# A change to a kernel

A Trainium2 kernel in raw Bass. Each change is traced through the code before it is run; then its result is given, and at the end why.

## The inputs

From the reference program:

~~~python
kernel_name = 'mk_seq_preln_d1_jaxref_r8_ea6a46'
_drawn_inputs = setup_inputs
def setup_inputs(seed: int=0):
    np.random.seed(seed)
    _w = jnp.asarray
    def _L0_attn_setup():
        import jax, jax.numpy as jnp
        import numpy as np
        NQ, NKV, HD, SW = (32, 8, 64, 64)
        QM = NQ // NKV
        def _rope_tables(L):
            inv_freq = (1.0 / 1024.0) ** jnp.linspace(0.0, 1.0, HD // 4)
            inv_freq = jnp.concatenate([inv_freq, jnp.zeros(HD // 4)])
            theta = jnp.arange(L, dtype=jnp.float32)[:, None] * inv_freq[None, :]
            return (jnp.cos(theta), jnp.sin(theta))
        def _apply_rope(x, cos, sin):
            x1, x2 = jnp.split(x, 2, axis=-1)
            return jnp.concatenate([x1 * cos + x2 * sin, -x1 * sin + x2 * cos], axis=-1)
        key = jax.random.key(seed)
        k1, k2, k3 = jax.random.split(key, 3)
        B, L, D = (1, 256, 256)
        x = jax.random.normal(k1, (B, L, D), jnp.float32)
        W_qkv = jax.random.normal(k2, (D, (NQ + 2 * NKV) * HD), jnp.float32) * 0.02
        W_out = jax.random.normal(k3, (NQ * HD, D), jnp.float32) * 0.02
        s = jnp.zeros((1, NKV, QM), jnp.float32)
        return {'x': x, 'W_qkv': W_qkv, 'W_out': W_out, 's': s}
    _L0_attn_in = _L0_attn_setup()
    def _L0_ffn_setup():
        import math
        import jax, jax.numpy as jnp
        import numpy as np
        NUM_EXPERTS = 8
        TOP_K = 2
        CAP_FACTOR = 1.25
        D_MODEL = 256
        D_HIDDEN = 1024
        B, S = (4, 256)
        key = jax.random.key(seed)
        ks = jax.random.split(key, 6)
        x = jax.random.normal(ks[0], (B, S, D_MODEL), dtype=jnp.float32)
        gating_w = jax.random.normal(ks[1], (D_MODEL, NUM_EXPERTS), dtype=jnp.float32) * (1.0 / math.sqrt(D_MODEL))
        w1 = jax.random.normal(ks[2], (NUM_EXPERTS, D_MODEL, D_HIDDEN), dtype=jnp.float32) * (1.0 / math.sqrt(D_MODEL))
        b1 = jnp.zeros((NUM_EXPERTS, D_HIDDEN), dtype=jnp.float32)
        w2 = jax.random.normal(ks[3], (NUM_EXPERTS, D_HIDDEN, D_MODEL), dtype=jnp.float32) * (1.0 / math.sqrt(D_HIDDEN))
        b2 = jnp.zeros((NUM_EXPERTS, D_MODEL), dtype=jnp.float32)
        return {'x': x, 'gating_w': gating_w, 'w1': w1, 'b1': b1, 'w2': w2, 'b2': b2}
    _L0_ffn_in = _L0_ffn_setup()
    _d = {'L0_attn_x': _L0_attn_in['x'], 'L0_attn_W_qkv': _L0_attn_in['W_qkv'], 'L0_attn_W_out': _L0_attn_in['W_out'], 'L0_attn_s': _L0_attn_in['s'], 'L0_ffn_gating_w': _L0_ffn_in['gating_w'], 'L0_ffn_w1': _L0_ffn_in['w1'], 'L0_ffn_b1': _L0_ffn_in['b1'], 'L0_ffn_w2': _L0_ffn_in['w2'], 'L0_ffn_b2': _L0_ffn_in['b2']}
    _x0 = _d['L0_attn_x']
    _d['L0_attn_x'] = jax.random.normal(jax.random.fold_in(jax.random.key(seed), 1), (4, 512, 256), dtype=_x0.dtype)
    del _x0
    return _d
def setup_inputs(seed=0):
    import zlib
    import numpy as np
    out = dict(_drawn_inputs(seed))
    spreads = {'L0_attn_s': (0.0, 0.1), 'L0_ffn_b1': (0.0, 0.1), 'L0_ffn_b2': (0.0, 0.1)}
    factors = {}
    for name, (base, spread) in spreads.items():
        noise = np.random.default_rng([zlib.crc32(name.encode()), seed]).standard_normal(out[name].shape)
        drawn = base * np.exp(spread * noise) if base else spread * noise
        out[name] = jnp.asarray(drawn.astype(out[name].dtype))
    for name, factor in factors.items():
        out[name] = (out[name] * factor).astype(out[name].dtype)
    return out
~~~

## The kernel

This version passes the check below. Parts that the changes do not touch are left out, as marked.

~~~python
from contextlib import ExitStack
import concourse.bass as bass
from concourse import mybir
from concourse.alu_op_type import AluOpType as ALU
F32 = mybir.dt.float32
F32R = mybir.dt.float32r
U32 = mybir.dt.uint32
ACT = mybir.ActivationFunctionType
AX = mybir.AxisListType.X
P = 128
B, L, D = 4, 512, 256
T = B * L
TILES = T // P
TPB = L // P
KC = D // P
NKV, QM, HD = 8, 4, 64
NQ = NKV * QM
GROUPS = B * NKV
BAND = 64
GW = QM * HD + 2 * HD
RH = HD // 4
PAIRS = QM // 2
UNITS = QM * TPB
# ... lines 24 to 33 left out
BLK = 32
QUADS = P // BLK
# ... lines 36 to 46 stand in the diff
        def sb(name, shape, dt=F32, c=ctx):
            return c.enter_context(nc.sbuf_tensor(name, shape, dt))
        banks = [ctx.enter_context(nc.psum_tensor(f"bank{i}", [P, 512], F32)) for i in range(8)]
        FFN2 = banks[3:8]
        PV, SCORE, PROJ = banks[0:4], banks[4:7], banks[7]
# ... lines 52 to 57 left out
        SCORE_OF = [(1, 2), (0, 1), (2, 0), (1, 2), (0, 1), (2, 0), (1, 2), (1, 0)]
# ... lines 59 to 98 left out
        s_const = sem("s_const")
        s_x_in = [None] + [sem(f"s_x_in{b}") for b in range(1, B)]
# ... lines 101 to 106 stand in the diff
        s_recip_in = sem("s_recip_in")
        s_wo_in = [sem(f"s_wo_in{i}") for i in range(2)]
# ... lines 109 to 139 left out
        s_proj = sem("s_proj")
        s_proj_part = sem("s_proj_part")
# ... lines 142 to 147 stand in the diff
        s_scores = sem("s_scores")
        s_neg_max = sem("s_neg_max")
# ... lines 150 to 154 left out
        s_pv = sem("s_pv")
# ... lines 156 to 210 left out
        actx = ExitStack()
        w_raw = [sb(f"w_raw{i}", [P, KC, GW], c=actx) for i in range(2)]
        w_hi = [sb(f"w_hi{i}", [P, KC, GW], F32R, c=actx) for i in range(2)]
        w_lo = [sb(f"w_lo{i}", [P, KC, GW], F32R, c=actx) for i in range(2)]
        xcur = [sb(f"xcur{i}", [P, 2, KC, L], F32R, c=actx) for i in range(2)]
# ... lines 216 to 233 stand in the diff
        sink_exp = sb("sink_exp", [P, UNITS], c=actx)
        denom = sb("denom", [P, UNITS], c=actx)
        recip = sb("recip", [P, BLK], c=actx)
        recip_t = sb("recip_t", [P, BLK], c=actx)
        recip_wide = sb("recip_wide", [P, QUADS, 2 * P], c=actx)
# ... lines 239 to 245 stand in the diff
        w1_hi = sb("w1_hi", [P, KC, HID], F32R, c=mctx)
        sb("behind_w1_hi", [P, 512], c=mctx)
        w1_raw = sb("w1_raw", [P, KC, HID], c=mctx)
        w1_lo = sb("w1_lo", [P, KC, HID], F32R, c=mctx)
# ... lines 250 to 278 left out
        def later(n):
            return not isinstance(n, int) or n > 0
# ... lines 281 to 284 left out
        PROJ_AT = {-6: Q23}
# ... lines 286 to 292 stand in the diff
            at += blocks
        WARM_AT = (4, 6, 12, 14)
# ... lines 295 to 301 stand in the diff
            return 2 * (n // 8) + n % 2, n // 2 % TPB
        def all_periods(eng, step, route, ahead):
            for g in range(GROUPS + 1):
                done = g // NKV - 1
# ... lines 306 to 371 left out
        def count_bank(last):
# ... lines 373 to 378 stand in the diff
        @block.sync
        def _(sp):
            for t in range(TPB):
                sp.dma_start(x_sb[:, t, :], x_rows[:, t, :]).then_inc(s_tile_in[t], 16)
            QW, KW = NQ * HD, NKV * HD
            w_rows = w_qkv.rearrange("(c p) n -> p c n", p=P)
            def load_w(g, j):
                if later(g - 1):
                    sp.wait_ge(s_w_lo, g - 1)
                k = g % NKV
                sp.dma_start(w_raw[j][:, :, 0:QM * HD],
                             w_rows[:, :, bass.ds(k * (QM * HD), QM * HD)]).then_inc(s_w_in[j], 16)
                sp.dma_start(w_raw[j][:, :, QM * HD:QM * HD + HD],
                             w_rows[:, :, bass.ds(k * HD + QW, HD)]).then_inc(s_w_in[j], 16)
                sp.dma_start(w_raw[j][:, :, QM * HD + HD:GW],
                             w_rows[:, :, bass.ds(k * HD + (QW + KW), HD)]).then_inc(s_w_in[j], 16)
            def swap_halves(g, c):
                q = g * CHUNKS + c
                sp.wait_ge(s_chunk_out, q + 1)
                for base in (0,) if c == KV else (0, HD):
                    for to, of in ((0, HD // 2), (HD // 2, 0)):
# ... lines 400 to 407 stand in the diff
                    sp.wait_ge(s_v_in[(g - 1) % 2], ((g - 1) // 2 + 1) * (16 * QUADS))
                sp.dma_start(v_rows, v_next[:, :, :].rearrange("p t d -> p (t d)")).then_inc(s_v_out, 16)
            def v_in(g, j):
                sp.wait_ge(s_v_out, g * 16 + 16)
                if later(g - 1):
                    sp.wait_ge(s_pv, g - 1 + 1)
                for a in range(QUADS):
                    sp.dma_start(v_quads[j][a * BLK:(a + 1) * BLK, :, :],
                                 v_rows.rearrange("(c j) n -> j c n", j=BLK)).then_inc(s_v_in[j], 16)
# ... lines 417 to 421 left out
            def recip_spread(g):
# ... lines 423 to 425 left out
                for p in range(PAIRS):
                    sp.dma_start(recip_wide[p * HD:(p + 1) * HD, :, :].rearrange("p a (c i) -> p a c i", i=BLK),
                                 recip_rows.rearrange("(x a c) i -> x a c i", x=1, a=QUADS)[:, :, p * 8:p * 8 + 8, :]
                                 .broadcast_to([HD, QUADS, 8, BLK])).then_inc(s_recip_in, 16)
# ... lines 430 to 436 left out
            swap_halves(0, Q23)
# ... lines 438 to 443 stand in the diff
                             x_sb[:, b * TPB:(b + 1) * TPB, :]).then_inc(s_out_init, 16)
            for g in range(GROUPS - 1):
                if g > 0:
                    recip_out(g - 1)
# ... lines 448 to 459 stand in the diff
                return slot_rows[e * CAP:(e + 1) * CAP, :].rearrange("(p j) d -> p j d", j=SLOTT)
# ... lines 461 to 464 left out
            def weights_in(e):
# ... lines 466 to 469 left out
                sp.wait_ge(s_w2_lo, e)
# ... lines 471 to 477 stand in the diff
            sp.dma_start(slots[0][:, :, :], slot_rows_of(0)).then_inc(s_old_in, 16)
            recip_out(GROUPS - 1)
            recip_spread(GROUPS - 1)
# ... lines 481 to 494 left out
        def _(pool):
# ... lines 496 to 506 left out
            own(nc.gpsimd.memset(x2T[:, 0:KC + 1, :], 0.0))
            nc.gpsimd.memset(x2T[:, KC, 0:1].bitcast(U32), int(NOWHERE)).then_inc(s_const, 1)
            def split(g, j, half):
# ... lines 510 to 517 stand in the diff
                    for c in (KV, Q01, Q23):
                        nc.gpsimd.tensor_tensor(w_lo[j][:, :, chunk_cols(c)], w_raw[j][:, :, chunk_cols(c)],
                                                w_hi[j][:, :, chunk_cols(c)].bitcast(F32),
                                                ALU.subtract).then_inc(s_w_lo if c == Q23 else s_w_first, 1)
                else:
                    nc.gpsimd.tensor_tensor(w_lo[j][:, :, :], w_raw[j][:, :, :], w_hi[j][:, :, :].bitcast(F32),
                                            ALU.subtract).then_inc(s_w_lo, 1)
# ... lines 525 to 541 left out
            split(0, 0, 0)
            before_group = steps[0]
# ... lines 544 to 554 stand in the diff
                nc.gpsimd.tensor_tensor(swapped, swapped, rope_sb[rows, 1, :], ALU.mult).then_inc(s_pool, 1)
# ... lines 556 to 569 stand in the diff
                    nc.gpsimd.tensor_tensor(
                        sink_arg[:, :].rearrange("p (c t h) -> p c t h", c=PAIRS, h=2),
                        neg_max[j][:, :].rearrange("p (c t h) -> p c t h", c=PAIRS, h=2),
                        sink_neg[:, (g % NKV) * QM:(g % NKV + 1) * QM].rearrange("p (c h) -> p c h", h=2).unsqueeze(2)
                        .broadcast_to([P, PAIRS, TPB, 2]), ALU.subtract).then_inc(s_sink_arg, 1)
# ... lines 575 to 602 left out
            def pool_route(r, b, last):
                if r == ROOT_AT and not last:
                    root_of(b + 3, slice(0, TPB), rstd)
                    minus_product(norm_bias[:, :], mean_var[:, 0:TPB, 0], slice(0, TPB)).then_inc(s_rstd, 1)
                    pool.wait_ge(s_top, b * (2 * TPB) + 2 * TPB)
                    minus_product(neg_top[:, :], top_val[:, :, 0], slice(0, TPB)).then_inc(s_neg_top, 1)
                if r == TURN_X_LAST and last:
                    pool.wait_ge(s_residual, 2 * GROUPS)
# ... lines 611 to 618 left out
                for c in SCATTER_AT.get(r, ()):
                    if not last:
                        pool.wait_ge(s_recip_in, ((b + 1) * NKV + r // UNITS) * 32)
# ... lines 622 to 631 left out
            def w1_low_first():
                pool.wait_ge(s_w1_hi, 1)
                nc.gpsimd.tensor_tensor(w1_lo[:, :, :], w1_raw[:, :, :], w1_hi[:, :, :].bitcast(F32),
# ... lines 635 to 641 stand in the diff
                if m in LATE_ROOT_AT:
                    i = LATE_ROOT_AT[m]
# ... lines 644 to 666 left out
        def _(act):
# ... lines 668 to 672 left out
            def norm_hi(n):
                act.wait_ge(s_norm_turned, n + 1)
                if n // TPB > 1:
                    act.wait_ge(s_proj, (n // TPB - 1) * NKV * CHUNKS)
                nc.scalar.activation(xT_part(n, 0), norm_bank(n)[:, 0:D].rearrange("p (c q) -> p c q", c=KC),
                                     ACT.Copy).then_inc(s_xT_hi, 1)
# ... lines 679 to 685 stand in the diff
                nc.scalar.activation(chunk_sb[c][:, :].rearrange("p (c a i) -> p a c i", a=QUADS, i=BLK),
                                     chunk_bank(c, g)[:, :].rearrange("p (a c i) -> p a c i", a=QUADS, i=BLK),
                                     ACT.Copy).then_inc(s_chunk_out, 1)
            def v_copy(g):
                act.wait_ge(s_v_turned, g + 1)
                if g > 0:
# ... lines 692 to 697 stand in the diff
                if n == V_NEXT_AT:
                    v_copy(g)
                if 0 <= n < UNITS:
                    act.wait_ge(s_neg_max, g * UNITS + n + 1)
# ... lines 702 to 707 stand in the diff
                        act.wait_ge(s_residual, 2 * g - 1)
                    nc.scalar.activation(y_sb[1][:, 1, :], PV[3][:, 0:D], ACT.Copy).then_inc(s_y_first_out, 1)
                if n == Y_OUT_AT and g < GROUPS - 1:
                    act.wait_ge(s_y, 2 * g + 2 + 1)
                    nc.scalar.activation(y_sb[1][:, 0, :], PV[1][:, 0:D], ACT.Copy).then_inc(s_y_out, 1)
                    if later(g):
                        act.wait_ge(s_residual, 2 * g)
                    for second in range(2):
                        ins = nc.scalar.activation(y_sb[0][:, second, :], PV[2 * second][:, 0:D], ACT.Copy)
                    ins.then_inc(s_y_out, 1)
                if n == SINK_AT:
                    act.wait_ge(s_sink_arg, g + 1)
# ... lines 720 to 727 stand in the diff
            def taken(rows):
                return rows.rearrange("p (a c i) -> p a c i", a=QUADS, i=BLK)
# ... lines 730 to 741 stand in the diff
            for h in (0, HD):
                for to, of in ((h, h + HD // 2), (h + HD // 2, h)):
                    ins = nc.scalar.activation(spread(swap_sb[Q01][to:to + HD // 2, :]), taken(PROJ[of:of + HD // 2, :]),
                                               ACT.Copy)
# ... lines 746 to 761 left out
            def w1_split(e, kc):
                if kc == 0:
                    act.wait_ge(s_w1_in, e * 16 + 32)
                    if e == 0:
                        act.wait_ge(s_proj, GROUPS * CHUNKS)
                    if e > 0:
                        act.wait_ge(s_hidden, e * HC)
                ins = nc.scalar.activation(w1_hi[:, kc, :], w1_raw[:, kc, :], ACT.Copy)
                if kc == KC - 1:
                    ins.then_inc(s_w1_hi, 1)
            def w2_split(e, half):
# ... lines 773 to 779 stand in the diff
                ins = nc.scalar.activation(w2_hi[e % 2][:, rows, :], w2_raw[:, rows, :], ACT.Copy)
                if half == 1:
                    ins.then_inc(s_w2_hi, 1)
            def act_ahead(m):
                if m in W1_IN_AT:
                    kc = W1_IN_AT[m]
                    act.wait_ge(s_proj, (B - 1) * NKV * CHUNKS)
# ... lines 787 to 793 stand in the diff
                                  w2[0].rearrange("(c p) n -> p c n", p=P)[:, rows, :]).then_inc(s_w2_in, 16)
                if m == B1_AT:
                    act.wait_ge(s_b1_turned, 1)
                    nc.scalar.activation(b1_sb[:, :, :], PROJ[:, 0:E * HC].rearrange("p (e c) -> p e c", e=E),
                                         ACT.Copy).then_inc(s_b1, 1)
# ... lines 799 to 830 left out
            def act_route(r, b, last):
                if r == (X2T_LAST + 1 if last else STD_AT):
                    act.wait_ge(s_logits_t, b + 1)
                    nc.scalar.activation(x2T[:, 0, :], logits_bank(last)[:, 0:P], ACT.Copy).then_inc(s_logits_out, 1)
                    act.wait_ge(s_var, b + 4)
                    square_root(slice(0, TPB))
                    if last:
                        act.wait_ge(s_denom, GROUPS)
                        nc.scalar.activation(sink_exp[:, 0:1], identity[:, 0:1], ACT.Exp)
                if r in X2T_AT:
# ... lines 841 to 843 left out
                    nc.scalar.activation(x2T[:, half * 4:half * 4 + 4, :],
                                         turned_bank(half, last)[:, :].rearrange("p (c q) -> p c q", c=4),
                                         ACT.Copy).then_inc(s_x2T, 1)
# ... lines 847 to 904 left out
        def _(dve):
# ... lines 906 to 930 left out
            def normalise(n, t):
                nc.vector.tensor_scalar(xn2[:, n % TPB, 0:D], x_sb[:, n, :], mean_var[:, t, 0:1],
                                        rstd[:, t:t + 1], ALU.subtract, ALU.mult).then_inc(s_norm, 1)
            def norm_lo(n):
                dve.wait_ge(s_xT_hi, n + 1)
                nc.vector.tensor_tensor(xT_part(n, 1), norm_bank(n)[:, 0:D].rearrange("p (c q) -> p c q", c=KC),
                                        xT_part(n, 0).bitcast(F32), ALU.subtract).then_inc(s_xT_lo, 1)
            def dve_step(n, g, j):
                if 0 <= n < UNITS:
                    U = g * UNITS + n
                    h, t = head_tile(n)
                    dve.wait_ge(s_scores, U + 1)
                    nc.vector.tensor_tensor_reduce(
                        probs[(g * UNITS + n) % RING][:, :], SCORE[SCORE_OF[n // 2][n % 2]][:, :], mask[:, L - P - t * P:2 * L - P - t * P], -SCALE,
                        sink_neg[:, (g % NKV) * QM + h:(g % NKV) * QM + h + 1], ALU.add, ALU.min, neg_max[j][:, n:n + 1]).then_inc(s_neg_max, 1)
                u = n - 3
                if 0 <= u < UNITS and u % 2 == 0:
                    h, t = head_tile(u)
# ... lines 949 to 956 stand in the diff
                if n == RECIP_AT:
                    dve.wait_ge(s_denom, g + 1)
                    if later(g):
# ... lines 960 to 965 left out
                if n == HEADS_AT:
                    dve.wait_ge(s_pv, g + 1 + 1)
# ... lines 968 to 1000 left out
            nc.vector.tensor_scalar(mask_ge[:, :], mask[:, :], 0.0, MASKED, ALU.is_ge, ALU.mult).then_inc(s_mask, 1)
            def spread(rows):
                return rows.rearrange("p (c a i) -> p a c i", a=QUADS, i=BLK)
            def times_cos(c, rows):
                return nc.vector.tensor_tensor(spread(chunk_sb[c][rows, :]),
                                               chunk_bank(c)[rows, :].rearrange("p (a c i) -> p a c i", a=QUADS, i=BLK),
                                               spread(rope_sb[rows, 0, :]), ALU.mult).then_inc(s_turn, 1)
            def rotate_k():
                rows = slice(0, HD)
                dve.wait_ge(s_proj, KV + 1)
                dve.wait_ge(s_const, 2)
                for to, of in ((0, HD // 2), (HD // 2, 0)):
                    nc.vector.tensor_tensor(spread(swap_sb[KV][to:to + HD // 2, :]),
                                            PV[3][of:of + HD // 2, :].rearrange("p (a c i) -> p a c i", a=QUADS, i=BLK),
# ... lines 1015 to 1030 stand in the diff
            dve.wait_ge(s_sink, 1)
            def dve_route(r, b, last):
# ... lines 1033 to 1036 left out
                if r in STATS_AT and not last:
# ... lines 1038 to 1040 left out
                    dve.wait_ge(s_residual, b * (2 * NKV) + (2 * NKV - t % 2))
# ... lines 1042 to 1047 left out
                if r == CENTRE_AT:
                    dve.wait_ge(s_logits, b + 1)
                    dve.wait_ge(s_mean_part, b + 1)
                    nc.vector.tensor_tensor(logits[:, :, :], logits_bank(last)[:, P:2 * P].rearrange("p (t w) -> p t w", w=BLK)[:, :, 0:E],
                                            mean_part[:, :, :], ALU.subtract).then_inc(s_centred, 1)
# ... lines 1053 to 1160 left out
            def slots_split(e):
                for c in range(3):
                    n0, n1 = c * 512, min(KC * CAP, c * 512 + 512)
                    dve.wait_ge(s_slots_hi, e * 3 + (c + 1))
                    nc.vector.tensor_tensor(slots_lo[:, n0:n1], slot_bank(e, c)[:, 0:n1 - n0],
                                            slots_hi[:, n0:n1].bitcast(F32), ALU.subtract).then_inc(s_slots_lo, 1)
            def hidden_split(e):
                if later(e):
                    dve.wait_ge(s_expert, e * SLOTT)
                for c in range(HC):
# ... lines 1171 to 1174 left out
                    nc.vector.tensor_tensor(hidden_lo[:, c, :], hidden[c % 2][:, :],
                                            hidden_hi[:, c, :].bitcast(F32), ALU.subtract).then_inc(s_hidden_lo, 1)
# ... lines 1177 to 1187 left out
            def w1_low(e):
                dve.wait_ge(s_w1_hi, e + 1)
                nc.vector.tensor_tensor(w1_lo[:, :, :], w1_raw[:, :, :], w1_hi[:, :, :].bitcast(F32),
                                        ALU.subtract).then_inc(s_w1_lo, 1)
            def w2_low(e):
# ... lines 1193 to 1195 left out
                nc.vector.tensor_tensor(w2_lo[e % 2][:, :, :], w2_raw[:, :, :], w2_hi[e % 2][:, :, :].bitcast(F32),
                                        ALU.subtract).then_inc(s_w2_lo, 1)
# ... lines 1198 to 1209 left out
        def _(pe):
# ... lines 1211 to 1219 left out
            def pe_ahead(m):
                if m in LATE_TURN_AT:
                    pe.wait_ge(s_chunk_out, (m // UNITS + 1) * CHUNKS + Q01 + 1)
                    turn_norm(TPB + LATE_TURN_AT[m])
            def project(g, j, c):
                q = g * CHUNKS + c
                if g == 0:
                    pe.wait_ge(s_w_lo if c == Q23 else s_w_first, 1 if c == Q23 else c + 1)
# ... lines 1228 to 1230 left out
                for kc in range(KC):
                    for m, (part, w) in enumerate([(0, w_hi[j]), (1, w_hi[j]), (0, w_lo[j])]):
                        ins = nc.tensor.matmul(chunk_bank(c, g)[:, :], w[:, kc, chunk_cols(c)], xcur[g // NKV % 2][:, part, kc, :],
                                               start=(kc == 0 and m == 0), stop=(kc == KC - 1 and m == 2))
                ins.then_inc(s_proj, 1)
            def project_pair(g, j, second):
# ... lines 1237 to 1243 stand in the diff
                        pe.wait_ge(s_y_first_out, g - 2)
                for kc in range(KC):
                    for m, (part, w) in enumerate([(0, w_hi[j]), (1, w_hi[j]), (0, w_lo[j])]):
                        for p in range(2):
                            c, rows = (KV, Q01)[(p + second) % 2], slice(p * HD, (p + 1) * HD)
# ... lines 1249 to 1252 left out
                            if kc == KC - 1 and m == 2:
                                ins.then_inc((s_proj_part, s_proj)[second], 1)
            def turn_v(g):
                pe.wait_ge(s_chunk_out, g * CHUNKS + (Q01 if g > 0 else KV) + 1)
                if g % NKV == 3 and g > NKV:
                    pe.wait_ge(s_x2T, 2 * (g // NKV))
                if g % NKV == 4 and g > NKV:
                    pe.wait_ge(s_centred, g // NKV)
                if g % NKV == 5 and g > NKV:
                    pe.wait_ge(s_place, g // NKV)
# ... lines 1263 to 1282 left out
            def pe_step(n, g, j):
                if 0 <= n < UNITS and n % 2 == 0:
# ... lines 1285 to 1300 stand in the diff
                        pe.wait_ge(s_b1_in, 16)
                        nc.tensor.transpose(PROJ[:, 0:E * HC], b1_rows[:, :],
                                            identity[0:E * HC, 0:E * HC]).then_inc(s_b1_turned, 1)
                        pe.wait_ge(s_old_in, 16)
                        for bank in (2, 1, 0):
                            pe.wait_ge(s_neg_max, GROUPS * UNITS - bank)
                            old_rows(bank)
                    if PV_AT[n][0] == 0:
# ... lines 1309 to 1312 left out
                        if g + 2 < GROUPS:
                            pe.wait_ge(s_chunk_out, (g + 2) * CHUNKS + KV + 1)
                    for blk in PV_AT[n]:
                        c, d = divmod(blk, TPB)
                        for a in range(QUADS):
                            rows = slice(a * BLK, (a + 1) * BLK)
# ... lines 1319 to 1325 stand in the diff
                if g == 0 and n in WARM_AT:
# ... lines 1327 to 1332 left out
                if n in Y_AT:
                    half = Y_AT[n]
                    pe.wait_ge(s_heads, 2 * g + (half if g == GROUPS - 1 else 1) + 1 + 1)
                    if g < NKV and half == 0:
                        pe.wait_ge(s_wo_in[g % 2], (g // 2 + 1) * (16 * PAIRS))
# ... lines 1338 to 1344 left out
                    else:
                        if half == 1:
                            pe.wait_ge(s_y_part, 2 * g + 2)
                        for second in (half, 1 - half):
                            for h in range(2):
                                for p in range(PAIRS):
                                    a, rows = 2 * second + (p + half) % 2, slice(p * HD, (p + 1) * HD)
# ... lines 1352 to 1378 left out
            def pe_route(r, b, last):
# ... lines 1380 to 1394 left out
                if r in TURN_X_AT:
                    half = TURN_X_AT[r]
                    if last:
                        pe.wait_ge(s_heads, 2 * GROUPS + 1)
# ... lines 1399 to 1511 left out
def kernel(**inputs):
# ... lines 1513 to 1517 left out
    for name in _INS:
        a = np.ascontiguousarray(inputs[name])
        arrays[f"in_{name}"] = a
        args.append(nc.dram_tensor(f"in_{name}", a.shape, F32, kind="ExternalInput").ap())
    arrays["rope"] = rope_tables()
    args.append(nc.dram_tensor("rope", arrays["rope"].shape, F32, kind="ExternalInput").ap())
    args.append(nc.dram_tensor("out", (B, L, D), F32, kind="ExternalOutput").ap())
# ... lines 1525 to 1527 left out
~~~

## The check

Each version is built for the chip and then run in the instruction-level simulator with its race detector on. The run must end, and the outputs must be finite and agree with the reference within bounds. A version can fail by a data race, a semaphore race, a deadlock, NaN or inf, wrong values, a read of memory that it has not written, or a refusal by the build. The simulator fills memory that was never written with NaN and refuses most reads of bytes that still belong to an earlier tile.

## Change 1, to the kernel above

~~~diff
--- before.py
+++ after.py
@@ -36,11 +36,13 @@
 BLOCKS = L // BLK
 KV, Q01, Q23 = 0, 1, 2
 CHUNKS = 3
+SLOTS = 3
 def moe_layer(nc, x, w_qkv, w_out, sink, gate_w, w1, b1, w2, b2, rope, out):
     ctx = ExitStack()
     with ctx:
         slot_rows = nc.dram_tensor("slot_rows", (E * CAP, ROW), F32, kind="Internal").ap()
         v_rows = nc.dram_tensor("v_rows", (P, TPB * HD), F32, kind="Internal").ap()
+        w_parts = nc.dram_tensor("w_parts", (NKV, 2, P, KC * GW), F32, kind="Internal").ap()
         recip_rows = nc.dram_tensor("recip_rows", (P, BLK), F32, kind="Internal").ap()
         def sem(name):
             return ctx.enter_context(nc.semaphore(name))
@@ -101,6 +103,8 @@
         s_w_in = [sem(f"s_w_in{i}") for i in range(2)]
         s_w_hi = sem("s_w_hi")
         s_w_lo = sem("s_w_lo")
+        s_w_kept = sem("s_w_kept")
+        s_w_again = [sem(f"s_w_again{i}") for i in range(2)]
         s_v_out = sem("s_v_out")
         s_v_in = [sem(f"s_v_in{i}") for i in range(2)]
         s_recip_out = sem("s_recip_out")
@@ -142,6 +146,8 @@
         s_chunk_out = sem("s_chunk_out")
         s_swapped = [sem(f"s_swapped{i}") for i in range(CHUNKS)]
         s_rot = sem("s_rot")
+        s_qk_hi = sem("s_qk_hi")
+        s_qk_lo = sem("s_qk_lo")
         s_k_twice = sem("s_k_twice")
         s_v_turned = sem("s_v_turned")
         s_v_next = sem("s_v_next")
@@ -216,18 +222,18 @@
         chunk_sb = [sb(f"chunk_sb{i}", [P, L], c=actx) for i in range(CHUNKS)]
         swap_sb = [sb(f"swap_sb{i}", [P, L], c=actx) for i in range(CHUNKS)]
         rope_sb = sb("rope_sb", [P, 2, L], c=actx)
-        qk_st = [sb("qk_st0", [P, PAIRS + 1, L], c=actx)]
+        qk = [sb("qk0", [P, 2, PAIRS + 1, L], F32R, c=actx)]
         wo_sb = sb("wo_sb", [P, NKV * 2, D], c=actx)
         MASK_W = 2 * L - P
         mask = sb("mask", [P, MASK_W], c=actx)
         sink_neg = sb("sink_neg", [P, NQ], c=actx)
         y_sb = [sb(f"y_sb{i}", [P, 2, D], c=actx) for i in range(2)]
         v_next = sb("v_next", [P, TPB, HD], c=actx)
-        qk_st.append(sb("qk_st1", [P, PAIRS + 1, L], c=actx))
+        qk.append(sb("qk1", [P, 2, PAIRS + 1, L], F32R, c=actx))
         v_quads = [sb(f"v_quads{i}", [P, TPB, TPB * HD], c=actx) for i in range(2)]
         probs_ring = sb("probs_ring", [P, RING, L], c=actx)
         probs = [probs_ring[:, i, :] for i in range(RING)]
-        probs_t = [sb(f"probs_t{i}", [P, BLOCKS, UNITS * BLK], c=actx) for i in range(2)]
+        probs_t = sb("probs_t", [P, SLOTS, BLOCKS, 2 * P], c=actx)
         neg_max = [sb(f"neg_max{i}", [P, UNITS], c=actx) for i in range(2)]
         sums = [sb(f"sums{i}", [P, UNITS], c=actx) for i in range(2)]
         sink_arg = sb("sink_arg", [P, UNITS], c=actx)
@@ -239,7 +245,8 @@
         heads_sb = sb("heads_sb", [P, QUADS, 2 * P], c=actx)
         ones, before = recip_wide[:, 0, 0:P], heads_sb[:, 0, 0:P]
         xn1 = v_next[:, :, :].rearrange("p t d -> p (t d)")
-        mask_ge = probs_t[1][:, 0:2, :].rearrange("p b q -> p (b q)")[:, 0:MASK_W]
+        qk_first = probs_t[:, SLOTS - 1, 0:2 * PAIRS + 2, :].rearrange("p (c s) q -> p c (s q)", s=2)
+        mask_ge = probs_t[:, SLOTS - 1, 8:12, :].rearrange("p b q -> p (b q)")[:, 0:MASK_W]
         actx.close()
         mctx = ExitStack()
         w2_raw = sb("w2_raw", [P, HC, D], c=mctx)
@@ -286,7 +293,8 @@
         CHUNK_OUT_AT = {-15: KV, -13: Q01, -5: Q23}
         TURN_V_AT, V_NEXT_AT = -8, -7
         ROT_AT = {2: Q23, -12: KV, -11: Q01}
-        SPLIT_AT, SECOND_SPLIT_AT = -15, -10
+        QK_HI_AT, QK_LO_AT = {3: Q23, -9: KV, -6: Q01}, {3: Q23, -10: KV, -6: Q01}
+        W_HI_AT, SPLIT_AT, SECOND_SPLIT_AT = -7, -3, -10
         PV_AT, at = {}, 0
         for n, blocks in [(20, 5), (22, 5), (24, 6)]:
             PV_AT[n] = range(at, at + blocks)
@@ -295,7 +303,7 @@
         SINK_AT, DENOM_AT, RECIP_AT = 15, 16, 17
         HEADS_AT = 25
         Y_AT = {28: 0, 30: 1}
-        Y_FIRST_OUT_AT, Y_OUT_AT, RESIDUAL_AT = 30, 31, 38
+        Y_FIRST_OUT_AT, Y_OUT_AT, RESIDUAL_AT = 30, 31, 43
         ODD_ORDER = (1, 0)
         LAST_RESIDUAL_AT = {29: 0, 31: 1}
         def head_tile(n):
@@ -373,6 +381,14 @@
             return PV[3] if last else PROJ
         def slot_bank(e, c):
             return SCORE[c] if e == 0 else banks[c]
+        def qk_rows(c):
+            return slice(0, HD) if c == KV else slice(0, P)
+        def qk_part(g, c, part):
+            return qk[g % 2][qk_rows(c), part, PAIRS if c == KV else c - Q01, :]
+        def pair_slot(g, pair):
+            return (g * PAIRS + pair) % SLOTS
+        def rotated(q):
+            return q - CHUNKS + 1
         def chunk_cols(c):
             return slice(QM * HD, GW) if c == KV else slice((c - Q01) * P, (c - Q01) * P + P)
         block = ctx.enter_context(nc.Block())
@@ -400,8 +416,18 @@
                         sp.dma_start(swap_sb[c][base + to:base + to + RH, :],
                                      chunk_sb[c][base + of:base + of + RH, :]).then_inc(s_swapped[c], 16)
             def k_twice(g, j):
-                sp.wait_ge(s_rot, g * CHUNKS + 1)
-                sp.dma_start(qk_st[j][HD:P, PAIRS, :], qk_st[j][0:HD, PAIRS, :]).then_inc(s_k_twice, 16)
+                sp.wait_ge(s_qk_lo, rotated(g * CHUNKS + KV))
+                sp.dma_start(qk[j][HD:P, :, PAIRS, :].bitcast(F32), qk[j][0:HD, :, PAIRS, :].bitcast(F32)).then_inc(s_k_twice, 16)
+            def keep_w(g, j):
+                sp.wait_ge(s_w_lo, g + 1)
+                for part, w in enumerate((w_hi, w_lo)):
+                    sp.dma_start(w_parts[g, part], w[j][:, :, :].rearrange("p c n -> p (c n)").bitcast(F32)).then_inc(s_w_kept, 16)
+            def load_w_again(g, j):
+                sp.wait_ge(s_w_kept, NKV * 32)
+                sp.wait_ge(s_proj, (g - 1) * CHUNKS)
+                for part, w in enumerate((w_hi, w_lo)):
+                    sp.dma_start(w[j][:, :, :].rearrange("p c n -> p (c n)").bitcast(F32), w_parts[g % NKV, part]
+                                 ).then_inc(s_w_again[j], 16)
             def v_out(g):
                 sp.wait_ge(s_v_next, g + 1)
                 if g > 0:
@@ -438,6 +464,7 @@
             v_out(0)
             v_in(0, 0)
             load_w(2, 0)
+            keep_w(0, 0)
             def out_init(b):
                 sp.wait_ge(s_residual, (b + 1) * 2 * NKV)
                 sp.dma_start(out_rows[:, b * TPB:(b + 1) * TPB, :],
@@ -448,12 +475,16 @@
                     recip_spread(g - 1)
                 swap_halves(g + 1, KV)
                 swap_halves(g + 1, Q01)
-                k_twice(g + 1, (g + 1) % 2)
-                if g + 3 < GROUPS:
+                if g + 1 < NKV:
+                    keep_w(g + 1, (g + 1) % 2)
+                if g + 3 < NKV:
                     load_w(g + 3, (g + 3) % 2)
                 v_out(g + 1)
                 v_in(g + 1, (g + 1) % 2)
                 swap_halves(g + 1, Q23)
+                if NKV <= g + 3 < GROUPS:
+                    load_w_again(g + 3, (g + 3) % 2)
+                k_twice(g + 1, (g + 1) % 2)
                 if g % NKV == 1 and g > NKV:
                     out_init(g // NKV - 1)
             def slot_rows_of(e):
@@ -471,7 +502,6 @@
                 sp.dma_start(w2_raw[:, :, :], w2[e].rearrange("(c p) n -> p c n", p=P)).then_inc(s_w2_in, 16)
             recip_out(GROUPS - 2)
             recip_spread(GROUPS - 2)
-            sp.wait_ge(s_rot, GROUPS * CHUNKS)
             sp.wait_ge(s_scores, (GROUPS - 1) * UNITS)
             sp.dma_start(b1_rows[:, :], b1.rearrange("e (c p) -> (e c) p", p=P)).then_inc(s_b1_in, 16)
             sp.wait_ge(s_scattered, (B - 1) * (16 * TPB * TOPK))
@@ -510,8 +540,7 @@
                 pool.wait_ge(s_w_in[j], half * 48 + 48)
                 if later(g - 1):
                     pool.wait_ge(s_proj, (g - 1) * CHUNKS)
-                if g > 1:
-                    nc.gpsimd.tensor_copy(w_hi[j][:, :, :], w_raw[j][:, :, :]).then_inc(s_w_hi, 1)
+                    pool.wait_ge(s_w_kept, (g - 1) * 32)
                 pool.wait_ge(s_w_hi, g + 1)
                 if g == 0:
                     pool.wait_ge(s_norm, TPB)
@@ -544,11 +573,9 @@
             ROT_STEPS = 2
             def rotate(g, j, c):
                 q = g * CHUNKS + c
-                rows = slice(0, HD) if c == KV else slice(0, P)
+                rows = qk_rows(c)
                 pool.wait_ge(s_chunk_out, q + 1)
                 pool.wait_ge(s_swapped[c], g * 32 if c == KV else g * 64 if c == Q01 else (g + 1) * 64)
-                if c == KV and g > 1:
-                    pool.wait_ge(s_scores, (g - 1) * UNITS)
                 straight, swapped = chunk_sb[c][rows, :], swap_sb[c][rows, :]
                 base = before_group + (q - Q23) * ROT_STEPS
                 nc.gpsimd.tensor_tensor(straight, straight, rope_sb[rows, 0, :], ALU.mult).then_inc(s_pool, 1)
@@ -556,14 +583,20 @@
                 pool.wait_ge(s_pool, base + 2)
                 if q == Q23:
                     pool.wait_ge(s_rot, Q23)
-                nc.gpsimd.tensor_tensor(qk_st[j][rows, PAIRS if c == KV else c - Q01, :], straight, swapped,
+                nc.gpsimd.tensor_tensor(qk_first[:, c - Q01, :] if g == 0 else straight, straight, swapped,
                                         ALU.add).then_inc(s_rot, 1)
+            def qk_low(g, c):
+                pool.wait_ge(s_qk_hi, rotated(g * CHUNKS + c))
+                nc.gpsimd.tensor_tensor(qk_part(g, c, 1), chunk_sb[c][qk_rows(c), :], qk_part(g, c, 0).bitcast(F32),
+                                        ALU.subtract).then_inc(s_qk_lo, 1)
             pool.wait_ge(s_small_in, 16)
             def pool_step(n, g, j):
                 if n in ROT_AT and (g > 0 or ROT_AT[n] == Q23):
                     c = ROT_AT[n]
                     rotate(g, j, c)
-                if n == (SECOND_SPLIT_AT if g == 1 else SPLIT_AT) and 0 < g < GROUPS - 1:
+                if n in QK_LO_AT and g > 0:
+                    qk_low(g, QK_LO_AT[n])
+                if n == (SECOND_SPLIT_AT if g == 1 else SPLIT_AT) and 0 < g < NKV - 1:
                     split(g + 1, 1 - j, (g + 1) // 2)
                 if n == SINK_AT:
                     pool.wait_ge(s_neg_max, g * UNITS + UNITS)
@@ -635,7 +668,6 @@
                                         ALU.subtract).then_inc(s_w1_lo, 1)
             def w2_low_first():
                 pool.wait_ge(s_w2_hi, 1)
-                pool.wait_ge(s_rot, GROUPS * CHUNKS)
                 nc.gpsimd.tensor_tensor(w2_lo[0][:, :, :], w2_raw[:, :, :], w2_hi[0][:, :, :].bitcast(F32),
                                         ALU.subtract).then_inc(s_w2_lo, 1)
             def pool_ahead(m):
@@ -679,7 +711,9 @@
             def chunk_out(g, c):
                 q = g * CHUNKS + c
                 act.wait_ge(s_proj, q + 1 if g == 0 or c == Q23 else g * CHUNKS + 2)
-                if g > 0:
+                if g > 1:
+                    act.wait_ge(s_qk_lo, rotated(q - CHUNKS))
+                elif g == 1:
                     act.wait_ge(s_rot, q - CHUNKS + 1)
                 if c == Q23 and g > 0:
                     act.wait_ge(s_v_turned, g + 1)
@@ -692,6 +726,11 @@
                     act.wait_ge(s_v_out, g * 16)
                 nc.scalar.activation(v_next[:, :, :], turned_v_bank(g)[:, 0:TPB * HD].rearrange("p (c d) -> p c d", d=HD),
                                      ACT.Copy).then_inc(s_v_next, 1)
+            def qk_high(g, c):
+                act.wait_ge(s_rot, g * CHUNKS + c + 1)
+                if g > 1:
+                    act.wait_ge(s_scores, (g - 1) * UNITS)
+                nc.scalar.activation(qk_part(g, c, 0), chunk_sb[c][qk_rows(c), :], ACT.Copy).then_inc(s_qk_hi, 1)
             def act_step(n, g, j):
                 if n in CHUNK_OUT_AT:
                     chunk_out(g, CHUNK_OUT_AT[n])
@@ -702,6 +741,10 @@
                     nc.scalar.activation(probs[(g * UNITS + n) % RING][:, :], probs[(g * UNITS + n) % RING][:, :], ACT.Exp,
                                          bias=neg_max[j][:, n:n + 1], scale=-1.0,
                                          accum_out=sums[j][:, n:n + 1]).then_inc(s_probs, 1)
+                if n in QK_HI_AT and g > 0:
+                    qk_high(g, QK_HI_AT[n])
+                if n == (SECOND_SPLIT_AT if g == 1 else W_HI_AT) and 0 < g < NKV - 1:
+                    w_high(1 - j, (g + 1) // 2, g + 1)
                 if n == Y_FIRST_OUT_AT and g < GROUPS - 1:
                     act.wait_ge(s_y_high, 2 * g + 2)
                     if later(g):
@@ -720,8 +763,11 @@
                     if later(g):
                         act.wait_ge(s_denom, g)
                     nc.scalar.activation(sink_exp[:, :], sink_arg[:, :], ACT.Exp).then_inc(s_sink_exp, 1)
-            def w_high(j):
-                act.wait_ge(s_w_in[j], 48)
+            def w_high(j, half, g):
+                act.wait_ge(s_w_in[j], half * 48 + 48)
+                if later(g - 1):
+                    act.wait_ge(s_proj, (g - 1) * CHUNKS)
+                    act.wait_ge(s_w_kept, (g - 1) * 32)
                 nc.scalar.activation(w_hi[j][:, :, :], w_raw[j][:, :, :], ACT.Copy).then_inc(s_w_hi, 1)
             def spread(rows):
                 return rows.rearrange("p (c a i) -> p a c i", a=QUADS, i=BLK)
@@ -730,12 +776,12 @@
             act.wait_ge(s_ln, 2 * TPB)
             act.wait_ge(s_eps, 1)
             nc.scalar.activation(std[:, 0:TPB], mean_var[:, 0:TPB, 1], ACT.Sqrt, bias=eps_col[:, 0:1]).then_inc(s_std, 1)
-            w_high(0)
+            w_high(0, 0, 0)
             act.wait_ge(s_const, 2)
             nc.scalar.activation(sink_exp[:, 0:1], identity[:, 0:1], ACT.Exp)
             for n in range(TPB):
                 norm_hi(n)
-            w_high(1)
+            w_high(1, 0, 1)
             act.wait_ge(s_proj, KV + 1)
             nc.scalar.activation(spread(chunk_sb[KV][HD:P, :]), taken(PV[3][HD:P, :]), ACT.Copy).then_inc(s_chunk_out, 1)
             act.wait_ge(s_proj, Q01 + 1)
@@ -773,7 +819,7 @@
                 if half == 0:
                     act.wait_ge(s_w2_in, e * 16 + 32)
                     if e == 0:
-                        act.wait_ge(s_rot, GROUPS * CHUNKS)
+                        act.wait_ge(s_qk_lo, rotated(GROUPS * CHUNKS - 1))
                     if e > 1:
                         act.wait_ge(s_expert, (e - 1) * SLOTT)
                 rows = slice(half * (HC // 2), (half + 1) * (HC // 2))
@@ -787,7 +833,7 @@
                     act.dma_start(w1_raw[:, kc, :], w1[0, kc * P:(kc + 1) * P, :]).then_inc(s_w1_in, 16)
                 if m in W2_IN_AT:
                     rows = slice(W2_IN_AT[m] * (HC // 2), (W2_IN_AT[m] + 1) * (HC // 2))
-                    act.wait_ge(s_w_lo, GROUPS)
+                    act.wait_ge(s_w_lo, NKV)
                     if W2_IN_AT[m] == 1:
                         act.wait_ge(s_proj, (GROUPS - 1) * CHUNKS)
                     act.dma_start(w2_raw[:, rows, :],
@@ -949,8 +995,10 @@
                     dve.wait_ge(s_probs, g * UNITS + u + 2)
                     if u == 0 and later(g - 1):
                         dve.wait_ge(s_pv, g - 1 + 1)
+                    if u == UNITS // 2 and later(g):
+                        dve.wait_ge(s_pv, g + 1)
                     nc.vector.transpose(
-                        probs_t[j][:, :, (h // 2) * (2 * P):(h // 2 + 1) * (2 * P)]
+                        probs_t[:, pair_slot(g, h // 2), :, :]
                         .rearrange("p b (h q) -> p h b q", h=2)[:, :, :, t * BLK:(t + 1) * BLK],
                         probs_ring[:, (g * UNITS + u) % RING:(g * UNITS + u) % RING + 2, :].rearrange("p h (b k) -> p h b k", k=BLK)
                         ).then_inc(s_turned, 1)
@@ -1015,16 +1063,16 @@
                                             spread(rope_sb[of:of + HD // 2, 1, :]), ALU.mult).then_inc(s_turn, 1)
                 times_cos(KV, rows)
                 dve.wait_ge(s_turn, 3)
-                nc.vector.tensor_tensor(qk_st[0][HD:P, PAIRS, :], chunk_sb[KV][rows, :], swap_sb[KV][rows, :],
+                nc.vector.tensor_tensor(qk_first[HD:P, PAIRS, :], chunk_sb[KV][rows, :], swap_sb[KV][rows, :],
                                         ALU.subtract).then_inc(s_k_twice, 16)
-                nc.vector.tensor_tensor(qk_st[0][rows, PAIRS, :], chunk_sb[KV][rows, :], swap_sb[KV][rows, :],
+                nc.vector.tensor_tensor(qk_first[rows, PAIRS, :], chunk_sb[KV][rows, :], swap_sb[KV][rows, :],
                                         ALU.subtract).then_inc(s_rot, 1)
             def rotate_q():
                 dve.wait_ge(s_chunk_out, Q01 + 1)
                 times_cos(Q01, slice(0, P))
                 nc.vector.tensor_tensor(swap_sb[Q01][:, :], swap_sb[Q01][:, :], rope_sb[:, 1, :], ALU.mult).then_inc(s_turn, 1)
                 dve.wait_ge(s_turn, 5)
-                nc.vector.tensor_tensor(qk_st[0][:, 0, :], chunk_sb[Q01][:, :], swap_sb[Q01][:, :],
+                nc.vector.tensor_tensor(qk_first[:, 0, :], chunk_sb[Q01][:, :], swap_sb[Q01][:, :],
                                         ALU.add).then_inc(s_rot, 1)
             dve.wait_ge(s_sink_in, 16)
             nc.vector.tensor_scalar(sink_neg[:, :], sink_all, -1.0, None, ALU.mult).then_inc(s_sink, 1)
@@ -1237,7 +1285,10 @@
                 if second:
                     pe.wait_ge(s_proj_part, g * 2)
                 else:
-                    pe.wait_ge(s_w_lo, g + 1)
+                    if g < NKV:
+                        pe.wait_ge(s_w_lo, g + 1)
+                    else:
+                        pe.wait_ge(s_w_again[j], ((g - NKV) // 2 + 1) * 32)
                     pe.wait_ge(s_xT_lo, (g // NKV + 1) * TPB)
                     pe.wait_ge(s_chunk_out, g * CHUNKS)
                     if g > 2:
@@ -1285,16 +1336,31 @@
                     h, t = head_tile(n)
                     U = g * UNITS + n
                     if n == 0:
-                        pe.wait_ge(s_rot, g * CHUNKS + Q01 + 1)
+                        if g == 0:
+                            pe.wait_ge(s_rot, Q01 + 1)
+                        else:
+                            pe.wait_ge(s_qk_lo, rotated(g * CHUNKS + Q01))
                         pe.wait_ge(s_k_twice, g * 16 + 16)
                     if n == UNITS // 2:
-                        pe.wait_ge(s_rot, g * CHUNKS + Q23 + 1)
+                        if g == 0:
+                            pe.wait_ge(s_rot, Q23 + 1)
+                        else:
+                            pe.wait_ge(s_qk_lo, rotated(g * CHUNKS + Q23))
                     if later(U - 1):
                         pe.wait_ge(s_neg_max, U - 1)
-                    for hh in range(2):
-                        half = slice(hh * HD, (hh + 1) * HD)
-                        nc.tensor.matmul(SCORE[SCORE_OF[n // 2][hh]][:, :], qk_st[j][half, h // 2, t * P:(t + 1) * P],
-                                         qk_st[j][half, PAIRS, :], start=True, stop=True).then_inc(s_scores, 1)
+                    halves = [slice(hh * HD, (hh + 1) * HD) for hh in range(2)]
+                    outs = [SCORE[SCORE_OF[n // 2][hh]][:, :] for hh in range(2)]
+                    if g == 0:
+                        for half, out_bank in zip(halves, outs):
+                            nc.tensor.matmul(out_bank, qk_first[half, h // 2, t * P:(t + 1) * P],
+                                             qk_first[half, PAIRS, :], start=True, stop=True).then_inc(s_scores, 1)
+                    else:
+                        for m, (q_part, k_part) in enumerate([(0, 0), (1, 0), (0, 1)]):
+                            for half, out_bank in zip(halves, outs):
+                                ins = nc.tensor.matmul(out_bank, qk[j][half, q_part, h // 2, t * P:(t + 1) * P],
+                                                       qk[j][half, k_part, PAIRS, :], start=(m == 0), stop=(m == 2))
+                                if m == 2:
+                                    ins.then_inc(s_scores, 1)
                 if n in PV_AT:
                     if PV_AT[n][0] == 0 and g == GROUPS - 1:
                         pe.wait_ge(s_chunk_out, GROUPS * CHUNKS)
@@ -1319,7 +1385,7 @@
                             for p in range(PAIRS):
                                 ins = nc.tensor.matmul(PV[a][p * HD:(p + 1) * HD, 0:2 * P],
                                                        v_quads[j][rows, d, c * HD:(c + 1) * HD],
-                                                       probs_t[j][rows, blk, p * 2 * P:(p + 1) * 2 * P],
+                                                       probs_t[rows, pair_slot(g, p), blk, :],
                                                        start=(blk == 0), stop=(blk == BLOCKS - 1))
                     if blk == BLOCKS - 1:
                         ins.then_inc(s_pv, 1)
~~~

### Trace

1. The hunks in order:
   - `SLOTS = 3`; the DRAM tensor `w_parts` (8 groups × 2 parts).
   - New semaphores `s_w_kept`, `s_w_again[2]`, `s_qk_hi`, `s_qk_lo`.
   - `qk_st` (F32) becomes `qk` (F32R, two parts). `probs_t` becomes one tensor of 3 slots; `qk_first` and `mask_ge` are views of slot 2.
   - Step tables `QK_HI_AT`, `QK_LO_AT`, `W_HI_AT`, `SPLIT_AT`; `RESIDUAL_AT` goes from 38 to 43.
   - Helpers `qk_part`, `pair_slot`, `rotated`.
   - SP: `k_twice` waits on `s_qk_lo`; `keep_w` and `load_w_again` are added; the loop is reordered; one `s_rot` wait is dropped.
   - Pool: the `w_hi` copy leaves, a `s_w_kept` wait comes, `rotate` writes `chunk_sb`, `qk_low` is added.
   - ACT: `chunk_out` waits on `s_qk_lo`, `qk_high` is added, `w_high` now covers later groups; tail waits change.
   - DVE: the transposes use slots, with one added `s_pv` wait; group 0 rotates into `qk_first`.
   - PE: later projections wait on `s_w_again`; scores become three F32R matmuls; PV reads slots.

2. Space. Each `qk` is 2·3·512·4 = 12288 bytes per partition against 6144, so the pair adds 12288. `probs_t` falls from 2·16·512·4 = 65536 to 3·16·256·4 = 49152. The net is −4096 bytes, so space closes. `qk_first` takes blocks 0 to 5 (6·256 = 1536 = 3·512) and `mask_ge` takes 8 to 11 (1024 ≥ 896), without overlap.

3. Rotation counts. `rotated(q) = q - 2`: group 1 KV (q = 3) waits for 1, Q01 for 2, Q23 for 3. `qk_low` runs for `g > 0` only. Taking group g+1's step −16 as period g's step 0, Pool does Q23 of g at 3, KV of g+1 at 6 and Q01 at 10, so the increments follow q. ACT gives Q23 at 3, KV at 7 and Q01 at 10, in the same order. The middle trip g = 16: KV waits for 48−2 = 46 and 15·3 = 45 came before it. Last: q = 95 waits for 93 = 31·3.

4. Can `qk[g % 2]` be overwritten under a score matmul? `qk_high` has `act.wait_ge(s_scores, (g - 1) * UNITS)` for g > 1. For g = 3 that is 32, the scores of groups 0 and 1; `qk[1]` was last read by group 1. `qk_low` waits for `s_qk_hi`, and `k_twice` waits for `s_qk_lo`, so both inherit that order. Only the third matmul increments, one per bank, so a group still adds 16. The two accumulation groups interleave in different banks, each with its own start. The Trainium skill's PSUM page makes the zero region one bank × the quadrants written, so one start cannot clear the other's bits.

5. Slots. Group g pair 0 is slot 2g mod 3, previously used by index 2g−3, pair 1 of g−2. Pair 1 is index 2g+1, previously 2g−2, pair 0 of g−1. `HEADS_AT` waits `s_pv` at g+2 for group g, so the count after group k is k+2. At u = 0 the wait is g (group g−2 done); at u = 8 it is g+1 (group g−1 done). Both match. PV of g−1 ends at its step 24, step 8 of period g; unit 8 is transposed at step 11, so PE can get there. Slot 2 is first written by group 1 at u = 0; DVE has by then consumed every group 0 score through `s_scores`, so `qk_first` is free.

6. `w_hi` and `w_lo` storage. `keep_w(g, j)` has `sp.wait_ge(s_w_lo, g + 1)` and then two DMAs, each `.then_inc(s_w_kept, 16)`, so 32 per group. Calls: `keep_w(0, 0)` before the loop, then `if g + 1 < NKV: keep_w(g + 1, ...)`, that is trips g = 0 to 6 for groups 1 to 7. The full total is 8·32 = 256.

7. Are the low-count waits sound? `w_high` for group 2 waits `s_w_kept` ≥ 32 before overwriting `w_hi[0]`. ACT issues it at step −10. `keep_w(1, 1)` needs `s_chunk_out` ≥ 5, which ACT gives at −13, and `s_w_lo` ≥ 2. Neither waits for group 0's copies to land. So four DMAs may be in flight on one semaphore while 32 is awaited. The DMA page of the Trainium skill says that two DMAs in flight sharing a semaphore can fill each other's count. This remains a possible semaphore race (and a possible overwrite under a DMA read), depending on whether both transfers are in flight together.

8. When is `load_w_again` first called? The condition is `NKV <= g + 3 < GROUPS` with NKV = 8, so the first trip is g = 5, for group 8 in slot 0. It begins with `sp.wait_ge(s_w_kept, NKV * 32)`, which is 256.
   Increments issued by SP before that point:
   - `keep_w(0)` before the loop: 32.
   - Trip 0: `keep_w(1)`, total 64.
   - Trip 3: `keep_w(4)`, total 160.
   - Trip 5: `keep_w(6)`, total 224.
   `keep_w(7, 1)` is issued in trip g = 6, by the same sync stream, after trip 5's wait. `s_w_kept` is new in this diff and only `keep_w` increments it.

9. Could another engine supply the missing 32? Pool's `split` and ACT's `w_high` only wait on `s_w_kept`. No clear or other increment is in the diff. SP therefore stops at 224 < 256 on every schedule, whatever the timing of the copies.

10. What follows from the stop: in trip 5, `k_twice(6, 0)` stands after the blocked `load_w_again(8, 0)`. PE at group 6, n = 0 waits `s_k_twice` ≥ 6·16+16 = 112 and only 96 has come. Scores of group 6 never issue, then DVE waits for `s_scores`, ACT for `s_neg_max`, and all engines stand still. Nothing in the chain can release SP.

11. Remaining places. `s_w_again[j]` counts ((g−8)//2+1)·32 = 32 for groups 8 and 9 and 64 for 10 and 11, right for two DMAs per group. `act.wait_ge(s_w_lo, NKV)` = 8 matches one `s_w_lo` per group for eight groups. `RESIDUAL_AT` 43 depends on a loop range that is left out.

12. Weighing. The stall of step 8 is certain: SP waits for 256 in trip 5 while the last 32 come from its own trip 6. The shared count of step 7 sits earlier in the run but depends on overlap and on how strictly shared DMA counts are judged. The forecast is a deadlock around group 6, with a semaphore race on `s_w_kept` as the alternative report.

Verdict before the run: it deadlocks (chance of passing: 2 in 100).

### Result

The version failed with a semaphore race.

~~~text
SemaphoreRace: Activation (I-2915) waits for semaphore $108 s_w_kept >= 32, which can be met by SP (I-83) (incremented it to 16), SP (I-84) (incremented it to 32) and also by SP (I-94) (incremented it to 48), SP (I-95) (incremented it to 64): on hardware the wait may pass after either.
~~~

## Trying a fix

Step 7 found this: the 16 and 32 come from SP's `keep_w(0, 0)`, the 48 and 64 from `keep_w(1, 1)`, against Activation's wait for 32. A semaphore per slot separates them. Step 8's unreachable 256 is mended too: slot j needs only its own four groups, 128.

~~~diff
--- before.py
+++ after.py
@@ -104,5 +104,5 @@
         s_w_hi = sem("s_w_hi")
         s_w_lo = sem("s_w_lo")
-        s_w_kept = sem("s_w_kept")
+        s_w_kept = [sem(f"s_w_kept{i}") for i in range(2)]
         s_w_again = [sem(f"s_w_again{i}") for i in range(2)]
         s_v_out = sem("s_v_out")
@@ -422,7 +422,7 @@
                 sp.wait_ge(s_w_lo, g + 1)
                 for part, w in enumerate((w_hi, w_lo)):
-                    sp.dma_start(w_parts[g, part], w[j][:, :, :].rearrange("p c n -> p (c n)").bitcast(F32)).then_inc(s_w_kept, 16)
+                    sp.dma_start(w_parts[g, part], w[j][:, :, :].rearrange("p c n -> p (c n)").bitcast(F32)).then_inc(s_w_kept[j], 16)
             def load_w_again(g, j):
-                sp.wait_ge(s_w_kept, NKV * 32)
+                sp.wait_ge(s_w_kept[j], NKV // 2 * 32)
                 sp.wait_ge(s_proj, (g - 1) * CHUNKS)
                 for part, w in enumerate((w_hi, w_lo)):
@@ -541,5 +541,5 @@
                 if later(g - 1):
                     pool.wait_ge(s_proj, (g - 1) * CHUNKS)
-                    pool.wait_ge(s_w_kept, (g - 1) * 32)
+                    pool.wait_ge(s_w_kept[j], half * 32)
                 pool.wait_ge(s_w_hi, g + 1)
                 if g == 0:
@@ -768,5 +768,5 @@
                 if later(g - 1):
                     act.wait_ge(s_proj, (g - 1) * CHUNKS)
-                    act.wait_ge(s_w_kept, (g - 1) * 32)
+                    act.wait_ge(s_w_kept[j], half * 32)
                 nc.scalar.activation(w_hi[j][:, :, :], w_raw[j][:, :, :], ACT.Copy).then_inc(s_w_hi, 1)
             def spread(rows):
~~~

Group g waits for `half * 32` on its slot, the copies of the earlier groups there. `keep_w(g, j)` needs `s_w_lo` at g + 1, which follows both engines' waits, so its increments are ordered after them. In trip 5 `keep_w(6, 0)` brings slot 0 to 128 before `load_w_again(8, 0)`; trip 6 does so for slot 1. The new risk is a second fault hidden by the early stop, such as the dropped `s_rot` waits over moved storage; a pass is still likelier. Chance of passing: 77 in 100.

The patched version passed the check.

The run confirms the semaphore per slot and ends without the deadlock of step 8; the patched version was not run on a chip. The patch cures both faults. It gives up no part of the change: the copies stay, and each wait names only its own buffer. No run tested the 128 apart from the split semaphore. The hidden second fault that the forecast feared did not appear in this check.

## Why change 1 failed

The rule, which the Trainium skill's DMA page supports: with two DMAs in flight on one semaphore, a later DMA's completions can fill the count before the earlier one has landed. Between DMAs on one semaphore, an increment that a wait did not count is safe only if ordered after the wait or after the increments counted. `keep_w(1, 1)` is neither.

Before the change Activation wrote `w_hi` for groups 0 and 1 and Pool wrote it for the later groups, no DMA in the printed lines read `w_hi`, and the loads already had a semaphore per slot, `s_w_in[j]`.

For the deadlock: a wait cannot be met by increments that its own stream issues after it.

A run on a chip could go wrong: `w_hi[0]` could be overwritten while its copy still reads it, spoiling `w_parts`.

The trace in hindsight. Step 12 and the last sentence of step 7 went wrong, not the reading of the lines. Step 7 had found the racing wait, but left it as dependent on "whether both transfers are in flight together". The message asks less: with no order between `keep_w(1, 1)` and the wait, either pair may meet it. Step 7's own finding, that neither wait of the second call covers group 0's copies, and that ACT gives the awaited `s_chunk_out` at −13, before its own wait at −10, settled this. Activation meets that wait ahead of group 2, while the stall of step 8 comes in SP's trip 5.

The arithmetic of step 8 stands: seven groups give 224 against `NKV * 32` = 256, and group 7's copies are issued in trip 6. That deadlock was never reported, since the race was what the check gave. The patched version does not have it: `s_w_kept[0]` reaches 128 by trip 5 and `s_w_kept[1]` by trip 6, which is all that `NKV // 2 * 32` asks.

To carry over. When a change makes successive DMAs count up one semaphore and a wait asks for an early total, check that each DMA that the wait does not count is issued only after that wait or after the counted DMAs have landed; if nothing orders them, rank the race by where the wait stands, ahead of any later stall.
